# A change to a kernel

A Trainium2 kernel in raw Bass. Each change is traced through the code before it is run; then its result is given, and at the end why.

## The inputs

The reference program's inputs, by name, type and shape:

~~~text
L0_attn_x: float32 [8, 512, 128]
L0_attn_wq: float32 [1024, 128]
L0_attn_wk: float32 [1024, 128]
L0_attn_wv: float32 [1024, 128]
L0_attn_wo: float32 [128, 1024]
L0_ffn_ew: float32 [6, 3]
L0_ffn_act_w: float32 [6]
L0_ffn_We: float32 [20, 128, 128]
L0_ffn_be: float32 [20, 128]
L0_ffn_Wq: float32 [6, 128, 128]
L0_ffn_Wk: float32 [6, 128, 128]
L0_ffn_Wv: float32 [6, 128, 128]
L0_ffn_Wo: float32 [6, 128, 128]
L0_ffn_ln_g: float32 [128]
L0_ffn_ln_b: float32 [128]
~~~

## The kernel

This version passes the check below. Parts that the changes do not touch are left out, as marked.

~~~python
from contextlib import ExitStack
import numpy as np
import concourse.bass as bass
import concourse.mybir as mybir
F32 = mybir.dt.float32
BF16 = mybir.dt.bfloat16
F32R = mybir.dt.float32r
ACT = mybir.ActivationFunctionType
ALU = mybir.AluOpType
AX = mybir.AxisListType
P = 128
B, S, D = 8, 512, 128
CH = S // P
# ... lines 14 to 66 left out
def fold_weights(nc, ew, act_w, We, be, Wq, Wk, Wv, Wo, folded):
# ... lines 68 to 70 left out
    with ExitStack() as ctx:
        def sb(name, shape, dt=F32):
            return ctx.enter_context(nc.sbuf_tensor(name, shape, dt))
        def sem(name):
            return ctx.enter_context(nc.semaphore(name))
# ... lines 76 to 82 left out
        ident = sb("f_ident", [P, P])
# ... lines 84 to 88 left out
        ps_t = [ctx.enter_context(nc.psum_tensor(f"f_pt{i}", [P, 512], F32)) for i in range(2)]
        ps_w = [ctx.enter_context(nc.psum_tensor(f"f_pw{i}", [P, 512], F32)) for i in range(2)]
        ps_b = ctx.enter_context(nc.psum_tensor("f_pb", [P, 512], F32))
# ... lines 92 to 111 left out
        BO = BIAS + 3 * CELLS
# ... lines 113 to 126 left out
        def _(pool):
            pool.memset(ident[:, :], 0.0).then_inc(ident_ready, 1)
            pool.wait_ge(ident_ready, 1)
            pool.affine_select(out=ident[:, :], in_=ident[:, :], compare_op=ALU.not_equal, fill=1.0, base=0,
                               pattern=[[-1, P]], channel_multiplier=1).then_inc(ident_ready, 1)
        @block.tensor
        def _(pe):
            pe.wait_ge(loaded, 16 * LOADS)
            pe.wait_ge(ident_ready, 2)
            pe.transpose(ps_b[:, 0:n_edges], be_rows[:, :], ident[0:n_edges, 0:n_edges]).then_inc(be_turned, 1)
            def weights(c):
                return w_qk[:, 0, c, :], w_qk[:, 1, c, :], w4[:, 2, c, :]
            for c in range(CELLS + 1):
                if c < CELLS:
                    if c >= 2:
                        pe.wait_ge(weT_ready, c - 1)
                    for n, e in enumerate(edges[c]):
                        mm = pe.transpose(ps_t[c % 2][:, n * P:(n + 1) * P], we[:, e, :], ident[:, :])
                    mm.then_inc(we_turned, 1)
                if c >= 1:
# ... lines 147 to 152 left out
                    for n in range(3):
                        mm = pe.matmul(ps_w[b % 2][:, n * P:(n + 1) * P], weT[:, b % 2, n, :], weights(b)[n],
                                       start=True, stop=True)
                    mm.then_inc(products, 1)
            pe.wait_ge(be_ready, 1)
            for c in range(CELLS):
                for n, e in enumerate(edges[c]):
                    at = BIAS + n * CELLS + c
                    mm = pe.matmul(ps_b[:, at:at + 1], weights(c)[n], be_cols[:, e:e + 1], start=True, stop=True)
            mm.then_inc(biases, 1)
            pe.wait_ge(bv_ready, 1)
            pe.wait_ge(qk_bias_ready, 2)
            for c in range(CELLS):
                mm = pe.matmul(ps_b[:, BO + c:BO + c + 1], w4[:, 3, c, :], bv[:, c:c + 1], start=True, stop=True)
            mm.then_inc(bo_product, 1)
        @block.scalar
        def _(act):
            act.wait_ge(loaded, 16 * LOADS)
            for n in range(2):
                for c in range(CELLS):
                    i = act.activation(w_qk[:, n, c, :].rearrange("p (a d h) -> p a d h", a=2, h=4),
                                       w4[:, n, c, :].rearrange("p (a h d) -> p a d h", a=2, h=4), ACT.Copy)
            i.then_inc(reordered, 1)
            for c in range(CELLS):
# ... lines 177 to 179 left out
                act.activation(weT[:, c % 2, :, :], ps_t[c % 2][:, 0:3 * P].rearrange("p (n k) -> p n k", n=3),
                               ACT.Copy).then_inc(weT_ready, 1)
        @block.vector
        def _(dve):
# ... lines 184 to 188 left out
            def scale(c, col, src, by, also=1.0):
                return dve.tensor_scalar(out[:, c, col:col + P], src, by, also, ALU.mult, ALU.mult)
            for c in range(CELLS):
# ... lines 192 to 194 left out
                i = dve.tensor_tensor(out=bq[:, c:c + 1], in0=be_cols[:, e:e + 1], in1=ew_t[:, 3 * c:3 * c + 1],
                                      op=ALU.mult)
# ... lines 197 to 206 left out
            dve.tensor_tensor(out=bv[:, :], in0=bias(2), in1=ew_of[:, 2, :], op=ALU.mult).then_inc(bv_ready, 1)
            dve.tensor_tensor(out=out[:, :, C_QK + 2 * P], in0=bias(1), in1=ew_of[:, 1, :],
                              op=ALU.mult).then_inc(qk_bias_ready, 1)
            dve.scalar_tensor_tensor(out=out[:, :, C_QK + 2 * P + 1], in0=bias(0), scalar=DH ** -0.5,
                                     in1=ew_of[:, 0, :], op0=ALU.mult, op1=ALU.mult).then_inc(qk_bias_ready, 1)
            dve.wait_ge(bo_product, 1)
            dve.tensor_tensor(out=bo[:, :], in0=ps_b[:, BO:BO + CELLS], in1=aw_t[:, :],
                              op=ALU.mult).then_inc(bo_scaled, 1)
# ... lines 215 to 218 left out
def ffn(nc, name, sems, x_in, x_out, ln_g, ln_b, folded, first_group, groups):
# ... lines 220 to 222 left out
    with ExitStack() as ctx:
        def sb(what, shape, dt=F32):
            return ctx.enter_context(nc.sbuf_tensor(f"{name}_{what}", shape, dt))
        def bank(what, dt=F32, n=512):
            return ctx.enter_context(nc.psum_tensor(f"{name}_{what}", [P, n], dt))
        def sem(what):
            return sems(f"ffn_{what}")
        def own_sem(what):
            return ctx.enter_context(nc.semaphore(f"{name}_{what}"))
        nodes = sb("nodes", [P, STREAMS * SLOTS, S])
        queries = [sb(f"queries{p}", [2 * HEAD_ROWS, H // 2, S]) for p in range(2)]
        keys = [sb(f"keys{p}", [2 * HEAD_ROWS, H // 2, S]) for p in range(2)]
        q_parts = [sb(f"q_parts{p}", [P, 2, S], F32R) for p in range(2)]
        k_parts = [sb(f"k_parts{p}", [P, 2, S], F32R) for p in range(2)]
        values = [sb(f"values{p}", [P, CH, H, 2 * DH]) for p in range(2)]
        v_source = [sb(f"v_source{p}", [P, S]) for p in range(2)]
        probs = [sb(f"probs{g}", [P, 4, CH, S]) for g in range(2)]
# ... lines 240 to 242 left out
        mixed = [sb(f"mixed{g}", [P, S]) for g in range(2)]
        inv_sum = sb("inv_sum", [P, 2, CH, 4])
        ctx_tok = sb("ctx_tok", [P, CH, H, DH])
        ctx_feat = sb("ctx_feat", [P, S])
# ... lines 247 to 249 left out
        ident = sb("ident", [P, P])
        zero = sb("zero", [P, S], BF16)
# ... lines 252 to 260 left out
        score_bank = [score_pair[i // 2][:, (i % 2) * S:(i % 2 + 1) * S] for i in range(CH)]
        shifted_bank = [bank(f"shifted{i}") for i in range(2)]
        mix_bank = bank("mix")
        work_bank = bank("work")
# ... lines 265 to 279 left out
        shifted_ready, exp_done = sem("shifted_ready"), sem("exp_done")
# ... lines 281 to 285 left out
        mix_turned, inv_done, ctx_done = sem("mix_turned"), sem("inv_done"), sem("ctx_done")
# ... lines 287 to 334 left out
        def max_events(j, pair):
            if j < 0:
                return max_events(j + H, pair) - MAX_EVENTS
            return 2 * j + j // 2 + (1, 3 if j % 2 else 2)[pair]
# ... lines 339 to 341 left out
        def _(pe):
            pe.wait_ge(consts_ready, 2)
            readers = []
            def claim_work():
                for r in readers:
                    wait(pe, *r)
            def to_work(*last_readers):
                readers[:] = last_readers
            def neg_turn(step, t, j):
# ... lines 351 to 354 left out
                claim_work()
                wait(pe, neg_split, st, tt, 4, u + 1)
                pe.transpose(work_bank[0:16, 0:P],
                             neg_parts[u % 2][:, :, :].rearrange("p n c -> p (n c)").bitcast(F32),
                             ident[:, :]).then_inc(neg_turned, 1)
                to_work((neg_copied, st, tt, 4, u + 1))
            def work(step, t, j, between):
                before, after = step.at(-2), step.at(2)
                tb, ta = (None if t is None else t - 2), (None if t is None else t + 2)
                if j == 0 and runs(t, 0):
                    claim_work()
                    wait(pe, v_source_ready, step, t, 1, 1)
                    wait(pe, wv_loaded[step.par], step, t, 16, 16, Step.half_count)
                    for c in range(CH):
                        mm = pe.matmul(work_bank[:, c * P:(c + 1) * P], v_source[step.par][:, c * P:(c + 1) * P],
                                       w_v[step.par][:, :], start=True, stop=True)
                    mm.then_inc(v_product, 1)
                    to_work((v_ready, step, t, 1, 1))
                if j in (1, 2) and runs(t, -2):
                    claim_work()
                    wait(pe, mixed_ready, before, tb, 2, j)
                    for c in range(CH):
                        mm = pe.transpose(work_bank[:, c * P:(c + 1) * P], mixed[j - 1][:, c * P:(c + 1) * P],
                                          ident[:, :])
                    mm.then_inc(mix_turned, 1)
                    to_work((ctx_done, before, tb, 2, j))
                if j == 3 and runs(t, -2):
                    claim_work()
                    for c in range(CH):
                        mm = pe.transpose(work_bank[:, c * P:(c + 1) * P],
                                          ctx_tok[:, c, :, :].rearrange("p h d -> p (h d)"), ident[:, :])
                    mm.then_inc(ctx_turned, 1)
                    to_work((ctx_ready, before, tb, 1, 1))
                if j == 4 and runs(t, -2):
                    claim_work()
                    wait(pe, wn_loaded[step.par], before, tb, 16, 16, Step.half_count)
                    wn = w_node[step.par]
                    pe.matmul(work_bank[:, :], wn[:, 0:P], nodes[:, before.node(q_slot), :], start=True, stop=False)
                    pe.matmul(work_bank[:, :], wn[:, P:2 * P], ctx_feat[:, :], start=False, stop=True)\
                        .then_inc(node_product, 1)
                    to_work((node_ready, before, tb, 1, 1))
                if j == 5 and runs(t, 2):
                    claim_work()
# ... lines 398 to 400 left out
                    pe.matmul(work_bank[:, :], w_qk[step.par][:, 0:P], nodes[:, after.node(k_slot), :],
                              start=True, stop=True).then_inc(k_product, 1)
                    to_work((k_hi, after, ta, 1, 1), (k_left, after, ta, 1, 1))
                if j == 6 and runs(t, 2):
                    claim_work()
                    wait(pe, node_ready, after, ta, 1, 1 - STREAMS)
                    pe.matmul(work_bank[:, :], w_qk[step.par][:, P:2 * P], nodes[:, after.node(q_slot), :],
                              start=True, stop=True).then_inc(q_product, 1)
                    to_work((q_hi, after, ta, 1, 1), (q_left, after, ta, 1, 1))
            def scores(step, t, j, i):
# ... lines 411 to 417 left out
                rows = slice(HEAD_ROWS * (j // 4), HEAD_ROWS * (j // 4) + SCORE_ROWS)
                mm = pe.matmul(score_bank[i], q[rows, j % 4, i * P:(i + 1) * P].bitcast(F32R),
                               k[rows, j % 4, :].bitcast(F32R), start=True, stop=True)
                if i % 2 or (j % 2 and i == 2):
                    mm.then_inc(scores_ready, 1)
            def shifted(step, t, j, i):
# ... lines 424 to 427 left out
                wait(pe, exp_done, st, tt, 32, 4 * h + i - 1)
# ... lines 429 to 432 left out
                rows = slice(HEAD_ROWS * (h // 4), HEAD_ROWS * (h // 4) + SHIFT_ROWS)
                pe.matmul(shifted_bank[i % 2][:, :], k[rows, h % 4, i * P:(i + 1) * P].bitcast(F32R),
                          q[rows, h % 4, :].bitcast(F32R), start=True, stop=True).then_inc(shifted_ready, 1)
            def mix(step, t, j):
# ... lines 437 to 443 left out
                wait(pe, exp_done, st, tt, 32, 16 * g + 12 + c + 1)
                for h in range(4):
                    mm = pe.matmul(mix_bank[32 * h:32 * h + 32, :], values[st.par][:, c, 4 * g + h, :],
                                   probs[g][:, h, c, :], start=(c == 0), stop=(c == CH - 1))
                mm.then_inc(mix_done, 1)
# ... lines 449 to 460 left out
            def inputs(group):
                for s in range(STREAMS):
                    pe.wait_ge(in_normed, half_norm(group * STREAMS + s))
                    for c in range(CH):
                        mm = pe.transpose(score_bank[s][:, c * P:(c + 1) * P], tokens[s][:, c, :], ident[:, :])
                    mm.then_inc(in_turned, 1)
# ... lines 467 to 476 left out
            for n in range(2 * STREAMS):
# ... lines 478 to 480 left out
                for c in range(CH):
                    cols = slice(c * P, (c + 1) * P)
                    src = tokens[s][:, c, :] if group == 0 else nodes[:, s * SLOTS + OUT_SLOT, cols]
                    mm = pe.transpose(score_bank[s][:, cols], src, ident[:, :])
                mm.then_inc(out_turned, 1)
        @block.scalar
        def _(act):
            def exp(step, t, j, i):
# ... lines 489 to 496 left out
                act.activation(probs[g][:, h % 4, i, :], shifted_bank[i % 2][:, :], ACT.Exp).then_inc(exp_done, 1)
            def mixed_out(step, t, j):
# ... lines 499 to 506 left out
                act.activation(mixed[g][:, :], mix_bank[:, :], ACT.Copy).then_inc(mixed_ready, 1)
            def neg_copy(step, t, j):
# ... lines 509 to 514 left out
                act.activation(neg_rows[u % 2][:, :], work_bank[0:16, 0:P], ACT.Copy).then_inc(neg_copied, 1)
            def work(step, t, j):
                before, after = step.at(-2), step.at(2)
                tb, ta = (None if t is None else t - 2), (None if t is None else t + 2)
                if j == 0 and runs(t, 0):
                    wait(act, v_product, step, t, 1, 1)
                    wait(act, mix_done, step, t, 8, -8)
                    act.activation(values[step.par][:, :, :, 0:DH],
                                   work_bank[:, :].rearrange("p (c h d) -> p c h d", c=CH, h=H),
                                   ACT.Copy).then_inc(v_ready, 1)
                if j == 3 and runs(t, -2):
                    wait(act, ctx_turned, before, tb, 1, 1)
                    wait(act, node_product, before, tb, 1, 0)
                    act.activation(ctx_feat[:, :], work_bank[:, :], ACT.Copy).then_inc(ctx_ready, 1)
                if j == 4 and runs(t, -2):
                    wait(act, node_product, before, tb, 1, 1)
                    act.activation(nodes[:, before.node(out_slot), :], work_bank[:, :], ACT.Identity,
                                   bias=w_node[step.par][:, 2 * P:2 * P + 1]).then_inc(node_ready, 1)
                for jj, product, parts, hi, col in ((5, k_product, k_parts, k_hi, 2 * P),
                                                    (6, q_product, q_parts, q_hi, 2 * P + 1)):
                    if j == jj and runs(t, 2):
# ... lines 536 to 538 left out
                        act.activation(parts[step.par][:, 0, :], work_bank[:, :], ACT.Identity,
# ... lines 540 to 556 left out
            def inputs(group):
                spreads(group * STREAMS, 0)
                for s in range(STREAMS):
                    act.wait_ge(in_turned, half_norm(group * STREAMS + s))
                    dst = nodes[:, s * SLOTS, :] if group == 0 else tokens[s][:, :, :].rearrange("p c n -> p (c n)")
                    act.activation(dst, score_bank[s], ACT.Copy).then_inc(in_ready, 1)
# ... lines 563 to 568 left out
        def _(dve):
            def maxima(step, t, j):
                if not runs(t, 0):
                    return
                for p in range(2):
# ... lines 574 to 578 left out
                    for n in range(parts):
                        dve.wait_ge(scores_ready, step.count(MAX_EVENTS, max_events(j, p) - (parts - 1 - n)))
                        width = 2 // parts
                        dve.tensor_reduce(neg_max[u % 2][:, col + n:col + n + width],
                                          score_pair[p][:, n * S:(n + width) * S].rearrange("p (c k) -> p c k", c=width),
                                          AX.X, ALU.max, negate=True).then_inc(max_done, 1)
            def work(step, t, j):
                before, after = step.at(-2), step.at(2)
                tb, ta = (None if t is None else t - 2), (None if t is None else t + 2)
                if j in (1, 2) and runs(t, -2):
                    g = j - 1
                    turned = work_bank[:, :].rearrange("p (c h n) -> p c h n", c=CH, h=4)
                    wait(dve, mix_turned, before, tb, 2, g + 1)
                    dve.reciprocal(inv_sum[:, g, :, :], turned[:, :, :, DH]).then_inc(inv_done, 1)
                    wait(dve, inv_done, before, tb, 2, g + 1)
                    wait(dve, ctx_turned, before, tb, 1, 0)
                    dve.tensor_tensor(out=ctx_tok[:, :, 4 * g:4 * g + 4, :], in0=turned[:, :, :, 0:DH],
                                      in1=inv_sum[:, g, :, :].unsqueeze(3).broadcast_to([P, CH, 4, DH]),
                                      op=ALU.mult).then_inc(ctx_done, 1)
                for jj, parts, hi, left, col in ((5, k_parts, k_hi, k_left, 2 * P),
                                                 (6, q_parts, q_hi, q_left, 2 * P + 1)):
                    if j == jj and runs(t, 2):
                        wait(dve, hi, after, ta, 1, 1)
                        dve.scalar_tensor_tensor(out=parts[step.par][:, 1, :], in0=work_bank[:, :],
# ... lines 603 to 623 left out
            def inputs(group):
# ... lines 625 to 628 left out
                for s in range(STREAMS):
                    n = group * STREAMS + s
                    dve.wait_ge(spread_done, norm(n))
                    dve.reciprocal(inv_spread[:, s, :], spread[:, s, :]).then_inc(inv_spread_done, 1)
                    dve.wait_ge(inv_spread_done, norm(n))
                    for c in range(CH):
                        i = dve.tensor_scalar(tokens[s][:, c, :], tokens[s][:, c, :], moments[:, s, c, 0:1],
                                              inv_spread[:, s, c:c + 1], ALU.subtract, ALU.mult)
                    i.then_inc(in_normed, 1)
            def second_inputs():
# ... lines 639 to 642 left out
                dve.tensor_scalar(gain[:, :], gain[:, :], 0.5, None, ALU.mult)
                dve.tensor_scalar(offset[:, :], offset[:, :], 0.5, None, ALU.mult).then_inc(halves_ready, 1)
# ... lines 645 to 647 left out
            for group in range(2):
# ... lines 649 to 652 left out
                for s in range(STREAMS):
                    n = group * STREAMS + s
                    dve.wait_ge(spread_done, norm(2 * STREAMS + n))
                    dve.reciprocal(inv_spread[:, s, :], spread[:, s, :]).then_inc(inv_spread_done, 1)
                    if group == 1:
                        dve.wait_ge(out_summed, half_norm(s))
                    for c in range(CH):
                        i = dve.scalar_tensor_tensor(out=tokens[s][:, c, :],
                                                     in0=score_bank[s][:, c * P:(c + 1) * P],
                                                     scalar=moments[:, s, c, 0:1], in1=gain[:, :],
                                                     op0=ALU.subtract, op1=ALU.mult)
# ... lines 664 to 668 left out
                    for c in range(CH):
                        cols = slice(c * P, (c + 1) * P)
                        i = dve.scalar_tensor_tensor(out=res[:, cols], in0=tokens[s][:, c, :],
                                                     scalar=inv_spread[:, s, c:c + 1], in1=res[:, cols],
                                                     op0=ALU.mult, op1=ALU.add)
                    i.then_inc(out_summed, 1)
        @block.gpsimd
        def _(pool):
# ... lines 677 to 715 left out
            pool.memset(ident[:, :], 0.0).then_inc(ident_zeroed, 1)
            pool.wait_ge(ident_zeroed, 1)
            pool.affine_select(out=ident[:, :], in_=ident[:, :], compare_op=ALU.not_equal, fill=1.0, base=0,
# ... lines 719 to 721 left out
            for n in range(2 * STREAMS):
# ... lines 723 to 727 left out
                pool.tensor_tensor(out=res, in0=res, in1=offset[:, :].unsqueeze(1).broadcast_to([P, CH, P]),
                                   op=ALU.add).then_inc(res_offset, 1)
        @block.sync
        def _(sp):
# ... lines 732 to 743 left out
            def place_qk(step, t, j):
# ... lines 745 to 748 left out
                par, rows = nxt.par, slice(HEAD_ROWS * half, HEAD_ROWS * (half + 1))
# ... lines 750 to 797 left out
AH, AD = 16, 64
PAIRS = AH // 2
ROPE_THETA = 10000.0
TILES = AH * AD // P
MASKED = -1e30
SCORE_LOADS = (((0, 0), (2, P)), ((1, 0),), ((3, 0),))
P_AT = (0, P, 3 * P, 6 * P)
TURN_LOADS = (((0, 0),), ((1, 0), (3, 3 * P)), ((2, 0),))
TURN_WIDTH = (S, S, 2 * P)
PT_AT = {0: 0, 1: S, 3: S + 3 * P, 2: 2 * S}
P_COLS = 10 * P
def rope_tables():
    inv = (1.0 / np.float32(ROPE_THETA) ** (np.arange(0, AD, 2, dtype=np.float32) / np.float32(AD))).astype(np.float32)
    angle = np.outer(inv, np.arange(S, dtype=np.float32)).astype(np.float32)
    cos, sin = np.cos(angle).astype(np.float32), np.sin(angle).astype(np.float32)
    return np.concatenate([cos] * 4), np.concatenate([-sin, sin] * 2)
def attention(nc, x_in, x_out, wq, wk, wv, wo, cos, sin, batches):
    with ExitStack() as ctx:
        def sb(what, shape, dt=F32):
            return ctx.enter_context(nc.sbuf_tensor(f"a_{what}", shape, dt))
        def bank(what):
            return ctx.enter_context(nc.psum_tensor(f"a_{what}", [P, 512], F32))
        def sem(what):
            return ctx.enter_context(nc.semaphore(f"a_{what}"))
        raw_w = [sb(f"raw_w{n}", [P, TILES, P]) for n in range(4)]
        w_q, w_k, w_v, w_o = turned_w = [sb(f"w_{n}", [P, TILES, P]) for n in "qkvo"]
        cos_k, sin_k, cos_q, sin_q = (sb(n, [P, S]) for n in ("cos_k", "sin_k", "cos_q", "sin_q"))
        ident = sb("ident", [P, P])
        ident_h = sb("ident_h", [P, P], BF16)
        causal = sb("causal", [P, P], BF16)
        eps = sb("eps", [P, 1])
        zero = sb("zero", [P, S], BF16)
        tokens = sb("tokens", [P, batches, CH, P])
        stats = sb("stats", [P, batches, CH, 6])
        moments = sb("moments", [P, batches, CH, 2])
        spread = sb("spread", [P, batches, CH])
        inv_spread = sb("inv_spread", [P, batches, CH])
        x_all = sb("x_all", [P, batches, S])
        x_now = sb("x_now", [P, S])
        q_raw, k_raw, q_swap, k_swap, q_cos, k_cos = (
            sb(n, [P, S]) for n in ("q_raw", "k_raw", "q_swap", "k_swap", "q_cos", "k_cos"))
        q_rot = [[sb(f"q_rot{p}{a}", [P, S]) for a in range(2)] for p in range(2)]
        k_rot = [sb(f"k_rot{p}", [P, S]) for p in range(2)]
# ... lines 841 to 847 stand in the diff
        result = sb("result", [P, CH, P])
        score_bank = [bank(f"score{i}") for i in range(3)]
        turn_bank = [bank(f"turn{i}") for i in range(2)]
        ctx_bank, out_bank, work_bank = bank("ctx"), bank("out"), bank("work")
        loaded, consts = sem("loaded"), sem("consts")
        zeros_ready, tables_ready = sem("zeros_ready"), sem("tables_ready")
        ident_zeroed, causal_zeroed = sem("ident_zeroed"), sem("causal_zeroed")
        w_turned, w_ready = sem("w_turned"), sem("w_ready")
        tok_loaded = [sem(f"tok_loaded{half}") for half in range(2)]
        stats_done, moments_done, spread_done = sem("stats_done"), sem("moments_done"), sem("spread_done")
        inv_spread_done, normed, turned_in, x_all_ready = (
            sem("inv_spread_done"), sem("normed"), sem("turned_in"), sem("x_all_ready"))
        x_now_ready = sem("x_now_ready")
        product, work_out = sem("product"), sem("work_out")
# ... lines 862 to 868 stand in the diff
        block = ctx.enter_context(nc.Block())
        LOADS = 6
        CONSTS = 3
        def pair(b, n, per=1, extra=0):
            return b * (PAIRS * per) + (n * per + extra)
        def head(b, n, a, per=1, extra=0):
            return b * (2 * PAIRS * per) + ((2 * n + a) * per + extra)
        def first_batch(b):
            return isinstance(b, int) and b == 0
        def stages(engine, stage):
            stage(0, 0, before=False)
            with engine.Fori(0, batches - 1) as b:
                for n in range(1, PAIRS + 1):
                    stage(b, n)
            for n in range(1, PAIRS - 1):
                stage(batches - 1, n)
            stage(batches - 1, PAIRS - 1, ahead=False)
            stage(batches - 1, PAIRS, this=False, ahead=False)
        halves = (slice(0, batches // 2), slice(batches // 2, batches))
        @block.sync
        def _(sp):
            x_src = x_in.rearrange("b (c p) d -> p b c d", p=P)
            x_dst = x_out.rearrange("b (c p) d -> p b c d", p=P)
            for half, part in enumerate(halves):
                sp.dma_start(tokens[:, part, :, :].rearrange("p b c d -> p (b c) d"),
                             x_in[part, :, :].rearrange("b (c p) d -> p (b c) d", p=P)).then_inc(tok_loaded[half], 16)
            for n, w in enumerate((wq, wk, wv)):
                sp.dma_start(raw_w[n][:, :, :], w.rearrange("(t p) d -> p t d", p=P)).then_inc(loaded, 16)
            sp.dma_start(raw_w[3][:, :, :], wo.rearrange("d (t p) -> d t p", p=P)).then_inc(loaded, 16)
            sp.dma_start(cos_k[:, :], cos).then_inc(loaded, 16)
            sp.dma_start(sin_k[:, :], sin).then_inc(loaded, 16)
            def swap(job_pair, in_loop):
                for which, (dst, src) in enumerate(((q_swap, q_raw), (k_swap, k_raw))):
                    wait_apart(sp, (loaded, 16 * LOADS), work_out, job_pair(3, which + 1))
                    if in_loop:
                        wait_apart(sp, (loaded, 16 * LOADS), q_ready if which == 0 else k_ready, job_pair(1, 0))
# ... lines 905 to 908 left out
            def stage(b, n, this=True, ahead=True, before=True):
                if ahead:
                    swap(lambda per, extra: pair(b, n + 1, per, extra), True)
                if n == PAIRS:
                    wait_apart(sp, (loaded, 16 * LOADS), summed, b + 2)
                    sp.dma_start(x_dst[:, b, :, :], result[:, :, :]).then_inc(stored, 16)
                    wait_apart(sp, (loaded, 16 * LOADS), stored, b * 16 + 16)
                    if this:
# ... lines 917 to 919 left out
        def _(pool):
            pool.memset(zero[:, :], 0.0)
            pool.memset(ident[:, :], 0.0).then_inc(ident_zeroed, 1)
            pool.wait_ge(ident_zeroed, 1)
            pool.affine_select(out=ident[:, :], in_=ident[:, :], compare_op=ALU.not_equal, fill=1.0, base=0,
                               pattern=[[-1, P]], channel_multiplier=1).then_inc(ident_zeroed, 1)
            pool.wait_ge(ident_zeroed, 2)
            pool.tensor_copy(ident_h[:, :], ident[:, :]).then_inc(consts, 1)
# ... lines 928 to 931 left out
            def sin_parts(job_pair):
                for which, (tile, table) in enumerate(((q_swap, sin_q), (k_swap, sin_k))):
                    pool.wait_ge(swapped[which], job_pair(64, 64))
                    pool.tensor_tensor(out=tile[:, :], in0=tile[:, :], in1=table[:, :], op=ALU.mult)\
# ... lines 936 to 946 left out
            def stage(b, n, this=True, ahead=True, before=True):
                if ahead:
                    if n == PAIRS - 1:
                        take_batch(b + 1, pair(b, PAIRS, 3, 0))
                    sin_parts(lambda per, extra: pair(b, n + 1, per, extra))
            stages(pool, stage)
        @block.tensor
        def _(pe):
            pe.wait_ge(consts, CONSTS)
            pe.wait_ge(loaded, 16 * LOADS)
            for w in range(4):
                for half in range(2):
# ... lines 959 to 961 left out
                    for t in range(4):
                        mm = pe.transpose(turn_bank[half][:, t * P:(t + 1) * P], raw_w[w][:, 4 * half + t, :],
                                          ident[:, :])
                    mm.then_inc(w_turned, 1)
            def inputs(part):
                for b in range(part.start, part.stop):
                    pe.wait_ge(normed, b + 1)
                    if b >= 3:
                        pe.wait_ge(x_all_ready, b - 2)
                    for c in range(CH):
                        mm = pe.transpose(score_bank[b % 3][:, c * P:(c + 1) * P], tokens[:, b, c, :], ident[:, :])
                    mm.then_inc(turned_in, 1)
            def claim_work(value):
                if value is not None:
                    pe.wait_ge(work_out, value)
            def project(w, n, free):
                claim_work(free)
                pe.matmul(work_bank[:, :], w[:, n, :], x_now[:, :], start=True, stop=True).then_inc(product, 1)
            def project_v(n, free):
                claim_work(free)
                for c in range(CH):
                    mm = pe.matmul(work_bank[:, c * P:(c + 1) * P], x_now[:, c * P:(c + 1) * P], w_v[:, n, :],
                                   start=True, stop=True)
                mm.then_inc(product, 1)
            def scores(b, n, a, banks):
                first = n == 0 and a == 0 and first_batch(b)
                par = n % 2
                if a == 0 and 0 in banks:
                    pe.wait_ge(q_ready, pair(b, n, 1, 1))
                    pe.wait_ge(k_ready, pair(b, n, 1, 1))
                for bank_n in banks:
                    load = SCORE_LOADS[bank_n]
                    if not first:
                        pe.wait_ge(exp_done, head(b, n, a, 3, bank_n + 1 - 3))
                    for i, col in load:
                        out = score_bank[bank_n][:, col:col + (i + 1) * P]
                        pe.matmul(out, q_rot[par][a][:, i * P:(i + 1) * P], k_rot[par][:, 0:(i + 1) * P],
                                  start=True, stop=True, skip_group_check=True)
                        mm = pe.matmul(out[:, i * P:(i + 1) * P], ident_h[:, :], causal[:, :],
                                       start=False, stop=True, skip_group_check=True)
                    mm.then_inc(scores_ready, 1)
            def turn(b, n, a, loads):
# ... lines 1004 to 1010 stand in the diff
                        pe.wait_ge(turn_out_act, head(b, n, a, 2, 0))
                    if x == 2:
                        pe.wait_ge(turn_out_dve, head(b, n, a, 1, 1))
                    for j, col in load:
                        for i in range(j, CH):
                            at = col + (i - j) * P
# ... lines 1017 to 1022 stand in the diff
                for j in range(CH):
                    for a in range(2):
                        mm = pe.matmul(ctx_bank[AD * a:AD * a + AD, j * P:], v_tok[n % 2][:, j, AD * a:AD * a + AD],
                                       probs_t[a][:, PT_AT[j]:PT_AT[j] + (CH - j) * P],
                                       start=(j == 0), stop=(j == CH - 1), skip_group_check=True)
                mm.then_inc(mixed, 1)
            def project_out(b, n):
                pe.wait_ge(ctx_out, pair(b, n, 1, 1))
                if n == 0:
                    pe.wait_ge(summed, b + 1)
                for c in range(CH):
                    mm = pe.matmul(out_bank[:, c * P:(c + 1) * P], ctx_t[:, c * P:(c + 1) * P], w_o[:, n, :],
                                   start=(n == 0 and c == 0), stop=(n == PAIRS - 1), skip_group_check=True)
                mm.then_inc(projected, 1)
            inputs(halves[0])
            pe.wait_ge(w_ready, 8)
            pe.wait_ge(x_now_ready, 1)
            project(w_q, 0, None)
            project(w_k, 0, 1)
            project_v(0, 2)
            inputs(halves[1])
            pe.wait_ge(x_all_ready, batches)
            pe.wait_ge(zeros_ready, 1)
            def stage(b, n, this=True, ahead=True, before=True):
                nxt = (n + 1) % PAIRS
                if ahead:
                    if n == PAIRS - 1:
                        pe.wait_ge(x_now_ready, b + 2)
                    project(w_q, nxt, pair(b, n + 1, 3, 0))
                if this:
                    scores(b, n, 0, (0, 1, 2))
                if ahead:
                    project(w_k, nxt, pair(b, n + 1, 3, 1))
                if before:
                    turn(b, n - 1, 1, (0, 1))
                if this:
                    scores(b, n, 1, (0, 1))
                if before:
                    turn(b, n - 1, 1, (2,))
# ... lines 1062 to 1071 stand in the diff
                if before:
                    project_out(b, n - 1)
            stages(pe, stage)
        @block.scalar
        def _(act):
            act.wait_ge(consts, CONSTS)
            for half, part in enumerate(halves):
                act.wait_ge(moments_done, half + 1)
                act.activation(spread[:, part, :], moments[:, part, :, 1], ACT.Sqrt, bias=eps[:, 0:1])\
                    .then_inc(spread_done, 1)
                for k in range(4 * half, 4 * half + 4):
                    act.wait_ge(w_turned, k + 1)
                    act.activation(turned_w[k // 2][:, k % 2 * 4:k % 2 * 4 + 4, :],
                                   turn_bank[k % 2][:, :].rearrange("p (t o) -> p t o", t=4), ACT.Copy)\
                        .then_inc(w_ready, 1)
            def inputs(part):
                for b in range(part.start, part.stop):
                    act.wait_ge(turned_in, b + 1)
                    act.activation(x_all[:, b, :], score_bank[b % 3][:, :], ACT.Copy).then_inc(x_all_ready, 1)
            def take(dst, job_pair, which, also=()):
                act.wait_ge(product, job_pair(3, which + 1))
                for s_, value in also:
                    act.wait_ge(s_, value)
                act.activation(dst, work_bank[:, :] if which < 2 else
                               work_bank[:, :].rearrange("p (c o) -> p c o", c=CH), ACT.Copy).then_inc(work_out, 1)
# ... lines 1097 to 1102 stand in the diff
                        last = act.activation(probs[a][:, P_AT[i]:P_AT[i] + (i + 1) * P],
                                              score_bank[bank_n][:, col:col + (i + 1) * P], ACT.Exp,
                                              bias=neg_max[a][:, i:i + 1], accum_out=sums[a][:, i:i + 1])
                    last.then_inc(exp_done, 1)
            def turn_out(b, n, a, x):
                act.wait_ge(turned, head(b, n, a, 3, x + 1))
                at = (0, S, 2 * S)[x]
                act.activation(probs_t[a][:, at:at + TURN_WIDTH[x]], turn_bank[(a + x) % 2][:, 0:TURN_WIDTH[x]],
                               ACT.Copy).then_inc(turn_out_act, 1)
            first = lambda per, extra: extra
            inputs(halves[0])
            take(q_raw[:, :], first, 0)
            take(k_raw[:, :], first, 1)
            take(v_tok[0][:, :, :], first, 2)
            inputs(halves[1])
            def stage(b, n, this=True, ahead=True, before=True):
                def job(per, extra):
                    return pair(b, n + 1, per, extra)
                if ahead:
                    take(q_raw[:, :], job, 0, ((swapped[0], job(64, 0)), (cos_done, job(2, -1))))
                if this:
                    exps(b, n, 0)
                if ahead:
                    take(k_raw[:, :], job, 1, ((swapped[1], job(64, 0)), (cos_done, job(2, 0))))
                if before:
                    turn_out(b, n - 1, 1, 1)
                    turn_out(b, n - 1, 1, 2)
# ... lines 1130 to 1137 stand in the diff
                    take(v_tok[(n + 1) % 2][:, :, :], job, 2)
                if this:
                    turn_out(b, n, 0, 2)
            stages(act, stage)
# ... lines 1142 to 1148 stand in the diff
                    for c in range(CH):
                        last = dve.bn_stats(stats[:, b, c, :], tokens[:, b, c, :])
                last.then_inc(stats_done, 1)
                dve.wait_ge(stats_done, half + 1)
                for b in range(part.start, part.stop):
                    for c in range(CH):
                        last = dve.bn_aggr(moments[:, b, c, :], stats[:, b, c, :])
                last.then_inc(moments_done, 1)
            for half, part in enumerate(halves):
                dve.wait_ge(spread_done, half + 1)
                dve.reciprocal(inv_spread[:, part, :], spread[:, part, :]).then_inc(inv_spread_done, 1)
                dve.wait_ge(inv_spread_done, half + 1)
                for b in range(part.start, part.stop):
                    for c in range(CH):
                        last = dve.tensor_scalar(tokens[:, b, c, :], tokens[:, b, c, :], moments[:, b, c, 0:1],
                                                 inv_spread[:, b, c:c + 1], ALU.subtract, ALU.mult)
                    last.then_inc(normed, 1)
            for p in range(2):
                for a in range(2):
                    i = dve.memset(q_rot[p][a][AD * (1 - a):AD * (1 - a) + AD, :], 0.0)
            i.then_inc(zeros_ready, 1)
            dve.wait_ge(loaded, 16 * LOADS)
            dve.tensor_scalar(cos_q[:, :], cos_k[:, :], AD ** -0.5, None, ALU.mult).then_inc(tables_ready, 1)
            dve.tensor_scalar(sin_q[:, :], sin_k[:, :], AD ** -0.5, None, ALU.mult).then_inc(tables_ready, 1)
            dve.wait_ge(tables_ready, 2)
            def cos_parts(job_pair):
                for which, (dst, src, table) in enumerate(((q_cos, q_raw, cos_q), (k_cos, k_raw, cos_k))):
                    dve.wait_ge(work_out, job_pair(3, which + 1))
                    dve.tensor_tensor(out=dst[:, :], in0=src[:, :], in1=table[:, :], op=ALU.mult)\
                        .then_inc(cos_done, 1)
            def rotate(par, job_pair):
                dve.wait_ge(cos_done, job_pair(2, 2))
                dve.wait_ge(sin_done, job_pair(2, 1))
                for a in range(2):
                    rows = slice(AD * a, AD * a + AD)
                    i = dve.tensor_tensor(out=q_rot[par][a][rows, :], in0=q_cos[rows, :], in1=q_swap[rows, :],
                                          op=ALU.add)
                i.then_inc(q_ready, 1)
                dve.wait_ge(sin_done, job_pair(2, 2))
                dve.tensor_tensor(out=k_rot[par][:, :], in0=k_cos[:, :], in1=k_swap[:, :], op=ALU.add)\
                    .then_inc(k_ready, 1)
            def maxima(b, n, a):
                for bank_n, load in enumerate(SCORE_LOADS):
                    dve.wait_ge(scores_ready, head(b, n, a, 3, bank_n + 1))
                    for i, col in load:
                        last = dve.tensor_reduce(neg_max[a][:, i:i + 1],
# ... lines 1195 to 1209 stand in the diff
            first = lambda per, extra: extra
            cos_parts(first)
            rotate(0, first)
            def stage(b, n, this=True, ahead=True, before=True):
                def job(per, extra):
                    return pair(b, n + 1, per, extra)
                if this:
                    maxima(b, n, 0)
# ... lines 1218 to 1234 stand in the diff
                    dve.tensor_tensor(out=result[:, :, :], in0=out_bank[:, :].rearrange("p (c d) -> p c d", c=CH),
                                      in1=result[:, :, :], op=ALU.add).then_inc(summed, 1)
            stages(dve, stage)
def macaron_kernel(nc, x, wq, wk, wv, wo, ew, act_w, We, be, Wq, Wk, Wv, Wo, ln_g, ln_b, cos, sin, out):
    folded = nc.dram_tensor("folded_weights", [CELLS, P, C_END], F32).ap()
    x1 = nc.dram_tensor("x_after_first_ffn", [B, S, D], F32).ap()
    x2 = nc.dram_tensor("x_after_attention", [B, S, D], F32).ap()
    stack = ExitStack()
    shared = {}
    def sems(name):
        if name not in shared:
            shared[name] = stack.enter_context(nc.semaphore(name))
        return shared[name]
    with stack:
        layers(nc, sems, x, wq, wk, wv, wo, ew, act_w, We, be, Wq, Wk, Wv, Wo, ln_g, ln_b, cos, sin, folded, x1, x2,
               out)
def layers(nc, sems, x, wq, wk, wv, wo, ew, act_w, We, be, Wq, Wk, Wv, Wo, ln_g, ln_b, cos, sin, folded, x1, x2, out):
    groups = B // STREAMS
    fold_weights(nc, ew, act_w, We, be, Wq, Wk, Wv, Wo, folded)
    ffn(nc, "ffn1", sems, x, x1, ln_g, ln_b, folded, 0, groups)
    attention(nc, x1, x2, wq, wk, wv, wo, cos, sin, B)
    ffn(nc, "ffn2", sems, x2, out, ln_g, ln_b, folded, groups, groups)
_INS = ["L0_attn_x", "L0_attn_wq", "L0_attn_wk", "L0_attn_wv", "L0_attn_wo", "L0_ffn_ew", "L0_ffn_act_w", "L0_ffn_We",
        "L0_ffn_be", "L0_ffn_Wq", "L0_ffn_Wk", "L0_ffn_Wv", "L0_ffn_Wo", "L0_ffn_ln_g", "L0_ffn_ln_b"]
def kernel(**inputs):
    import numpy as _np
    import concourse.bacc as _bacc
    from concourse import mybir as _mybir
    from concourse.bass_utils import run_bass_kernel_spmd as _run
    nc = _bacc.Bacc("TRN2", target_bir_lowering=False, num_devices=1)
    arrays, args = {}, []
    given = {name: _np.ascontiguousarray(inputs[name]) for name in _INS}
    given["rope_cos"], given["rope_sin"] = rope_tables()
    for name, a in given.items():
        arrays[f"in_{name}"] = a
        args.append(nc.dram_tensor(f"in_{name}", a.shape, _mybir.dt.from_np(a.dtype), kind="ExternalInput").ap())
    args.append(nc.dram_tensor("out_0", (B, S, D), F32, kind="ExternalOutput").ap())
# ... lines 1272 to 1274 left out
~~~

## The check

Each version is built for the chip and then run in the instruction-level simulator with its race detector on. The run must end, and the outputs must be finite and agree with the reference within bounds. A version can fail by a data race, a semaphore race, a deadlock, NaN or inf, wrong values, a read of memory that it has not written, or a refusal by the build. The simulator fills memory that was never written with NaN and refuses most reads of bytes that still belong to an earlier tile.

## Change 1, to the kernel above

~~~diff
--- before.py
+++ after.py
@@ -841,7 +841,8 @@
         v_tok = [sb(f"v_tok{p}", [P, CH, P]) for p in range(2)]
         neg_max = [sb(f"neg_max{a}", [P, CH]) for a in range(2)]
         sums = [sb(f"sums{a}", [P, CH]) for a in range(2)]
-        inv_sums = [sb(f"inv_sums{a}", [P, CH]) for a in range(2)]
+        inv_sums = [sb(f"inv_sums{p}", [P, 2, CH]) for p in range(2)]
+        inv_rows = sb("inv_rows", [P, S])
         probs = [sb(f"probs{a}", [P, P_COLS]) for a in range(2)]
         probs_t = [sb(f"probs_t{a}", [P, P_COLS]) for a in range(2)]
         ctx_t = sb("ctx_t", [P, S])
@@ -862,7 +863,7 @@
         swapped = [sem(n) for n in ("q_swapped", "k_swapped")]
         cos_done, sin_done, q_ready, k_ready = sem("cos_done"), sem("sin_done"), sem("q_ready"), sem("k_ready")
         scores_ready, max_done, exp_done = sem("scores_ready"), sem("max_done"), sem("exp_done")
-        inv_done, probs_ready = sem("inv_done"), sem("probs_ready")
+        inv_done, inv_turned, inv_out = sem("inv_done"), sem("inv_turned"), sem("inv_out")
         turned, turn_out_dve, turn_out_act = sem("turned"), sem("turn_out_dve"), sem("turn_out_act")
         mixed, ctx_out, projected = sem("mixed"), sem("ctx_out"), sem("projected")
         x_loaded, summed, stored = sem("x_loaded"), sem("summed"), sem("stored")
@@ -1004,7 +1005,7 @@
                 for x in loads:
                     load = TURN_LOADS[x]
                     if x == 0:
-                        pe.wait_ge(probs_ready, head(b, n, a, 1, 1))
+                        pe.wait_ge(exp_done, head(b, n, a, 3, 3))
                     if x == 0 and not (n == 0 and a == 0 and first_batch(b)):
                         pe.wait_ge(turn_out_act, head(b, n, a, 2, -1))
                     if x == 1 and not (n == 0 and a == 0 and first_batch(b)):
@@ -1017,6 +1018,13 @@
                             mm = pe.transpose(turn_bank[(a + x) % 2][:, at:at + P],
                                               probs[a][:, P_AT[i] + j * P:P_AT[i] + (j + 1) * P], ident[:, :])
                     mm.then_inc(turned, 1)
+            def turn_inverse(b, n, free):
+                claim_work(free)
+                pe.wait_ge(inv_done, head(b, n, 1, 1, 1))
+                for c in range(CH):
+                    mm = pe.transpose(work_bank[:, c * P:(c + 1) * P],
+                                      inv_sums[n % 2][:, :, c:c + 1].broadcast_to([P, 2, AD]), ident[:, :])
+                mm.then_inc(inv_turned, 1)
             def mix(b, n):
                 pe.wait_ge(turn_out_dve, pair(b, n, 2, 2))
                 pe.wait_ge(turn_out_act, pair(b, n, 4, 4))
@@ -1062,10 +1070,13 @@
                 if this:
                     scores(b, n, 1, (2,))
                 if before:
+                    turn_inverse(b, n - 1, pair(b, n + 1, 3, 2) if ahead else pair(b, n, 3, 3))
                     mix(b, n - 1)
                 if this:
                     turn(b, n, 0, (0, 1))
                 if ahead:
+                    if before:
+                        pe.wait_ge(inv_out, pair(b, n, 1, 0))
                     project_v(nxt, pair(b, n + 1, 3, 2))
                 if this:
                     turn(b, n, 0, (2,))
@@ -1097,6 +1108,7 @@
             def exps(b, n, a):
                 if not (n == 0 and first_batch(b)):
                     act.wait_ge(turned, head(b, n, a, 3, -3))
+                    act.wait_ge(inv_done, head(b, n, a, 1, -1))
                 for bank_n, load in enumerate(SCORE_LOADS):
                     act.wait_ge(max_done, head(b, n, a, 3, bank_n + 1))
                     for i, col in load:
@@ -1130,8 +1142,8 @@
                 if this:
                     exps(b, n, 1)
                 if before:
-                    act.wait_ge(mixed, pair(b, n, 1, 0))
-                    act.activation(ctx_t[:, :], ctx_bank[:, :], ACT.Copy).then_inc(ctx_out, 1)
+                    act.wait_ge(inv_turned, pair(b, n, 1, 0))
+                    act.activation(inv_rows[:, :], work_bank[:, :], ACT.Copy).then_inc(inv_out, 1)
                 if this:
                     turn_out(b, n, 0, 1)
                 if ahead:
@@ -1142,7 +1154,7 @@
         @block.vector
         def _(dve):
             dve.memset(eps[:, :], LN_EPS_BLOCK).then_inc(consts, 1)
-            dve.memset(inv_sums[0][:, :], 0.0).then_inc(summed, 1)
+            dve.memset(inv_sums[0][:, :, :], 0.0).then_inc(summed, 1)
             for half, part in enumerate(halves):
                 dve.wait_ge(tok_loaded[half], 16)
                 for b in range(part.start, part.stop):
@@ -1195,15 +1207,14 @@
                                                  score_bank[bank_n][:, col:col + (i + 1) * P], AX.X,
                                                  ALU.max, negate=True)
                     last.then_inc(max_done, 1)
-            def normalise(b, n, a):
+            def invert(b, n, a):
                 dve.wait_ge(exp_done, head(b, n, a, 3, 3))
-                dve.reciprocal(inv_sums[a][:, :], sums[a][:, :]).then_inc(inv_done, 1)
-                dve.wait_ge(inv_done, head(b, n, a, 1, 1))
-                for i in range(CH):
-                    cols = slice(P_AT[i], P_AT[i] + (i + 1) * P)
-                    last = dve.tensor_scalar(probs[a][:, cols], probs[a][:, cols], inv_sums[a][:, i:i + 1], None,
-                                             ALU.mult)
-                last.then_inc(probs_ready, 1)
+                dve.reciprocal(inv_sums[n % 2][:, a, :], sums[a][:, :]).then_inc(inv_done, 1)
+            def normalise(b, n):
+                dve.wait_ge(inv_out, pair(b, n, 1, 1))
+                dve.wait_ge(mixed, pair(b, n, 1, 1))
+                dve.tensor_tensor(out=ctx_t[:, :], in0=ctx_bank[:, :], in1=inv_rows[:, :], op=ALU.mult)\
+                    .then_inc(ctx_out, 1)
             def turn_out(b, n, a):
                 dve.wait_ge(turned, head(b, n, a, 3, 1))
                 dve.tensor_copy(probs_t[a][:, 0:S], turn_bank[a % 2][:, :]).then_inc(turn_out_dve, 1)
@@ -1218,17 +1229,19 @@
                 if before:
                     turn_out(b, n - 1, 1)
                 if this:
-                    normalise(b, n, 0)
+                    invert(b, n, 0)
                 if ahead:
                     cos_parts(job)
                 if this:
                     maxima(b, n, 1)
+                if before:
+                    normalise(b, n - 1)
                 if this:
                     turn_out(b, n, 0)
                 if ahead:
                     rotate((n + 1) % 2, job)
                 if this:
-                    normalise(b, n, 1)
+                    invert(b, n, 1)
                 if n == PAIRS:
                     dve.wait_ge(projected, pair(b, PAIRS, 1, 0))
                     dve.wait_ge(x_loaded, b * 16 + 16)
~~~

### Trace

1. The diff, hunk by hunk.
 - SBUF: `inv_sums` becomes two parity tiles [P, 2, CH]. `inv_rows` [P, S] is new, 2 KiB per partition.
 - Semaphores: `probs_ready` goes; `inv_turned` and `inv_out` come.
 - `turn`: x == 0 waits on `exp_done` instead of `probs_ready`.
 - `turn_inverse`: four transposes of broadcast `inv_sums` into `work_bank`, gated by `claim_work(free)` and `inv_done`.
 - PE `stage`: `turn_inverse` stands before `mix`; an `inv_out` wait stands before `project_v`.
 - `exps`: an added `inv_done` wait.
 - ACT `stage`: the `ctx_t` copy becomes a `work_bank` to `inv_rows` copy.
 - DVE: the memset is reshaped; `normalise(b, n, a)` splits into `invert` and a new `normalise(b, n)` that writes `ctx_t`; the stage calls are rearranged.

2. Shapes and values. Does the reciprocal reach the correct row and column? The operand `inv_sums[n % 2][:, :, c:c + 1].broadcast_to([P, 2, AD])` has 2 x 64 = 128 columns per partition. After the transpose, `work_bank` row 64a + d, column 128c + p holds `inv_sums[p, a, c]`. `sums[a][:, i]` belongs to query tile i, and `mix` puts head a at rows `AD * a:AD * a + AD` with query tokens in the columns. The factors match. Division after the mix is algebraically equal to division before it, since each factor depends only on head and query.

3. Operand legality. The transpose reads SBUF fp32 and writes fp32 to PSUM, 512 columns in one bank. The new DVE multiply takes one PSUM input, `ctx_bank`, and one SBUF input, `inv_rows`, which respects the Trainium skill's PSUM page: at most one PSUM tensor input for VectorE. The zero step sits in a free dim, not in dim 0. Printed lines show no conflict.

4. `sums` and `inv_sums` reuse. `exps(b, n, a)` overwrites `sums[a]`, last read by `invert(n-1, a)`. That invert brings `inv_done` to head(n-1, a) + 1 = head(n, a) - 1, exactly the added wait. For b = 0, n = 1, a = 0 it is 1, met by invert(0, 0). `invert(n, 0)` overwrites the parity tile read by `turn_inverse(n-2)`; DVE passed `normalise(n-2)`, whose `inv_out` wait follows that transpose. Each reciprocal waits for all three `exp_done` of its head, so its source is complete.

5. `probs` reuse. The in-place DVE scaling is gone, so PE needs only ACT's writes. `pe.wait_ge(exp_done, head(b, n, a, 3, 3))` is the count after that head's third load: 3 for head 0, 6 for head 1. Overwriting stays behind `turned` at 3 * head - 3, the previous use of the same a. Ordered.

6. `ctx_bank`, `ctx_t` and `inv_rows`. In stage n, `normalise(b, n-1)` waits `inv_out` and `mixed` at 8b + n. `project_out(b, n-1)` waits `ctx_out` at 8b + n before the next `mix` writes `ctx_bank`. The overwritten `ctx_t` was read by project_out(n-2), earlier on PE than the matmul that increments `mixed`; the Trainium skill's TensorE page says matmuls complete in program order. ACT rewrites `inv_rows` after `inv_turned` of stage n, which PE issues only after its `ctx_out` wait of stage n-1. So the DVE read of the old rows is finished.

7. `work_bank` on ordinary trips. Stage (0, 1): q and k of pair 2 use claims 6 and 7. `turn_inverse(0, 0, pair(0, 2, 3, 2))` claims 8, meaning k has been taken. ACT copies out and sets `inv_out` to 1. PE waits `pair(0, 1, 1, 0)` = 1, then projects v. At (3, 4) the claim is 3 * 29 + 2 = 89 and the `inv_out` wait is 28; 28 copies have run through that stage. Ordered, and the v product cannot overwrite the inverse early.

8. Circular waits within a normal stage? PE issues all scores of (n, 1) and the last turn of (n-1, 1) before `turn_inverse`. ACT can therefore finish its two turn_outs and exps(n, 1), then the inverse copy. DVE finishes turn_out(n-1, 1) and maxima(n, 1) before `normalise(n-1)`, so `mix` can get both turn_out counts. The first heads of stage n are turned after `mix`, and both consumers read them after the inverse and normalise work. No cycle there.

9. The tail stages have `ahead=False`, so the other claim applies: `pair(b, n, 3, 3)`. `work_out` comes only from `take`, three per prepared pair. Takes: 1 initial pair; 1 in stage (0, 0); 7 x 8 = 56 in the Fori with b 0..6 and n 1..8; 6 for b = 7, n = 1..6. The sum is 64 pairs, so `work_out` ends at 192.
 - Stage (7, 7): `pair(7, 7, 3, 3)` = 7 * 24 + 21 + 3 = 192. Met by the v take of stage (7, 6).
 - Stage (7, 8): `pair(7, 8, 3, 3)` = 7 * 24 + 24 + 3 = 195.

10. Can anything add the missing 3? The stage (7, 8) call is `stage(batches - 1, PAIRS, this=False, ahead=False)`, so ACT skips every `take`. Its inverse copy increments `inv_out`, not `work_out`. ACT itself then waits `inv_turned` >= 64, while only 63 inverse groups have completed. PE is stopped in `claim_work(195)` before it can issue the 64th group. DVE stops at `inv_out` >= 64 in `normalise(7, 7)`, so the final `ctx_out` and `summed` never come, and SP never stores the last batch. Omitted lines on other engines show no `work_out` producer, and the job numbering 3 per pair leaves no room for one: an extra increment would upset every claim.

11. Remaining tail hazard: stage (7, 7) skips the `inv_out` wait because `project_v` is absent, but `project_out(7, 6)` waits `ctx_out`, behind the inverse copy. No race precedes the stop.

12. Forecast: data flow and ordinary synchronisation close. The final stage's claim asks for 195 from a semaphore that ends at 192, on every schedule, so the run should hang at PE with ACT, DVE and SP behind it. The remaining doubt is only the builder's acceptance of the broadcast transpose operand.

Verdict before the run: it deadlocks (chance of passing: 3 in 100).

### Result

The version was refused by the build.

~~~text
AssertionError: matmul: the stationary operand (lhsT) lowers to [[8, 128], [4, 2], [0, 64]], which must be a [K, M] pattern with exactly one free dimension (got 3 dims including the partition dim); slice or rearrange lhsT so its free dims merge (the compiler back end: "RHS AP can only have one free dimension")
  line 1085, in _: stages(pe, stage)
  line 883, in stages: stage(b, n)
  line 1073, in stage: turn_inverse(b, n - 1, pair(b, n + 1, 3, 2) if ahead else pair(b, n, 3, 3))
  line 1025, in turn_inverse: mm = pe.transpose(work_bank[:, c * P:(c + 1) * P],
~~~

## Trying a fix

The build names the stationary operand of `turn_inverse`. The change slices `inv_sums[n % 2][:, :, c:c + 1]` from a [P, 2, CH] tile and broadcasts it to [P, 2, AD]: partitions step 8, heads step 4, copies step 0. Step 4 times 2 and step 0 times 64 cannot merge into one free dimension. Step 3 missed this; step 12 left it open. A repair must supply 128 mergeable columns per tile. Letting `invert` write each reciprocal 64 times into a [P, CH, P] tile gives a contiguous operand, keeps four transposes, and puts the zero step on a VectorE input, a form `ffn` already uses. Step 9's second fault stands behind it: claim 195 at stage (7, 8) against 192 takes, so the tail claim becomes `pair(b, PAIRS, 3, 0)`.

~~~diff
--- before.py
+++ after.py
@@ -842,5 +842,5 @@
         neg_max = [sb(f"neg_max{a}", [P, CH]) for a in range(2)]
         sums = [sb(f"sums{a}", [P, CH]) for a in range(2)]
-        inv_sums = [sb(f"inv_sums{p}", [P, 2, CH]) for p in range(2)]
+        inv_sums = [sb(f"inv_sums{p}", [P, CH, P]) for p in range(2)]
         inv_rows = sb("inv_rows", [P, S])
         probs = [sb(f"probs{a}", [P, P_COLS]) for a in range(2)]
@@ -1024,5 +1024,5 @@
                 for c in range(CH):
                     mm = pe.transpose(work_bank[:, c * P:(c + 1) * P],
-                                      inv_sums[n % 2][:, :, c:c + 1].broadcast_to([P, 2, AD]), ident[:, :])
+                                      inv_sums[n % 2][:, c, :], ident[:, :])
                 mm.then_inc(inv_turned, 1)
             def mix(b, n):
@@ -1071,5 +1071,5 @@
                     scores(b, n, 1, (2,))
                 if before:
-                    turn_inverse(b, n - 1, pair(b, n + 1, 3, 2) if ahead else pair(b, n, 3, 3))
+                    turn_inverse(b, n - 1, pair(b, n + 1, 3, 2) if ahead else pair(b, PAIRS, 3, 0))
                     mix(b, n - 1)
                 if this:
@@ -1210,5 +1210,6 @@
             def invert(b, n, a):
                 dve.wait_ge(exp_done, head(b, n, a, 3, 3))
-                dve.reciprocal(inv_sums[n % 2][:, a, :], sums[a][:, :]).then_inc(inv_done, 1)
+                dve.reciprocal(inv_sums[n % 2][:, :, AD * a:AD * a + AD],
+                               sums[a][:, :].unsqueeze(2).broadcast_to([P, CH, AD])).then_inc(inv_done, 1)
             def normalise(b, n):
                 dve.wait_ge(inv_out, pair(b, n, 1, 1))
~~~

Each `inv_sums[n % 2][:, c, :]` is 128 contiguous columns, head a in columns 64a to 64a + 63, so the transpose yields the same rows as intended. Both tail stages now claim 192, which the takes reach; `ctx_out` separates the two tail inverses in `work_bank`. The two tiles grow from 32 bytes to 2 KiB per partition each, which should fit beside the printed tiles. The remaining risk is an ordering through left-out lines. Chance of passing: 87 in 100.

The patched version passed the check.

The run confirms that the build accepts the contiguous operand and that the outputs agree; the patched version was not run on a chip. It cures the refusal and keeps division after the mix, with no wait added. It gives up the small tiles: each of the two takes 2 KiB per partition, and each reciprocal writes 256 columns instead of 4. No run tested the tail claim alone. The try's "must supply 128 mergeable columns per tile" is too strict: one transpose per head would have the single free dimension [0, 64].

## Why change 1 failed

The rule comes from the builder: outside DoubleRow mode, a stationary operand must be a [K, M] pattern with exactly one free dimension, and two dims like these, of 2 and 64 elements, merge only if the outer step equals the inner step times the inner count. Here 64 times 0 is 0, not 4. Before the change the inverse was a per-partition scalar of a VectorE multiply, and no broadcast of it reached TensorE.

A second rule stands behind it, by count: a wait is met only if the increments made before it and those still to come reach its count. In the printed lines `work_out` rises only in `take`, so a claim in a stage without `ahead` may not exceed the total. The refused build never got to run that wait.

On a chip. The build refuses this version, so no program exists and nothing reaches a chip.

The trace in hindsight. Step 3 went wrong. It placed the zero step "in a free dim, not in dim 0" and ended with "Printed lines show no conflict", but never wrote out the free dims of the stationary operand. Step 2 had rightly counted `[P, 2, AD]` as 128 columns, but that count does not show whether the dims merge. Step 12 named "the builder's acceptance of the broadcast transpose operand" as a leftover doubt, yet ranked a run-time hang above it, although a refusal by the build comes first.

The arithmetic of steps 9 and 10 holds: `pair(7, 8, 3, 3)` is 195, while 64 pairs of three takes end at 192. The hang is a second fault by that count, though no run showed it. The patched version does not have it: `pair(b, PAIRS, 3, 0)` is 192 in both tail stages.

To carry over. When a change feeds a sliced, broadcast or rearranged view to a transpose or matmul as the stationary operand, write out its [step, count] pairs and check that the free dims merge into one. Do this before ranking any run-time fault.
